# A change to a kernel

A Trainium2 kernel in raw Bass. Each change is traced through the code before it is run; then its result is given, and at the end why.

## The inputs

From the reference program:

~~~python
kernel_name = 'mk_early_fusion_embed_d2_tok_img768_r4_f64e65'
~~~

The reference program's inputs, by name, type and shape:

~~~text
x: float32 [8, 2, 128, 128]
x_txt: int32 [8, 128]
mask_BS_i2_0: int32 [8, 128]
L0_tok_proj_w: float32 [192, 512]
L0_tok_proj_b: float32 [192]
L0_tok_pos_emb: float32 [1, 64, 192]
L0_txt_token_table: float32 [8000, 192]
L0_txt_segm_table: float32 [3, 192]
L0_attn_W_biv: float32 [192, 192]
L0_attn_b_biv: float32 [192]
L0_attn_W_decay: float32 [1, 192]
L0_attn_b_decay: float32 [1]
L0_attn_W_in: float32 [192, 192]
L0_attn_b_in: float32 [192]
L0_ffn_router_w: float32 [192, 8]
L0_ffn_router_b: float32 [8]
L0_ffn_w1: float32 [8, 192, 288]
L0_ffn_b1: float32 [8, 288]
L0_ffn_w2: float32 [8, 288, 192]
L0_ffn_b2: float32 [8, 192]
L1_attn_qkv_w: float32 [576, 192]
L1_attn_proj_w: float32 [192, 192]
L1_attn_proj_b: float32 [192]
L1_ffn_ln_gamma: float32 [192]
L1_ffn_ln_beta: float32 [192]
L1_ffn_router_w: float32 [192, 8]
L1_ffn_w1: float32 [8, 192, 768]
L1_ffn_w2: float32 [8, 768, 192]
~~~

## The kernel

This version passes the check below. Parts that the changes do not touch are left out, as marked.

~~~python
from contextlib import ExitStack
import numpy as np
import concourse.bass as bass
from concourse import mybir
F32 = mybir.dt.float32
BF16 = mybir.dt.bfloat16
I32 = mybir.dt.int32
U32 = mybir.dt.uint32
ALU = mybir.AluOpType
ACT = mybir.ActivationFunctionType
AX = mybir.AxisListType.X
P = 128
B, NPATCH, NTXT, D = 8, 64, 128, 192
T = NPATCH + NTXT
NTOK = B * T
NJ = NTOK // P
NPJ = B * NPATCH // P
KC = 96
NK = D // KC
PD = 512
VOCAB, NSEG = 8000, 3
NB = D // 3
NCH = 4
NE = 8
TOPK = 2
NA = TOPK * NJ
NT = NTOK * TOPK // P + NE - 1
HID0, HID1 = 288, 768
HC0, HC1 = 96, 128
NK3 = D // 64
HALF1 = HID1 // 2
W1R = NK3 * HALF1
NH, HD = 12, 16
ROWS = NTOK + P
NPAD = 8
OROWS = NTOK + NPAD * P
EPS = 1e-5
TCH = 64
NCHUNK = T // TCH
PBLK = (8,) * 7
PAIRS = sum(PBLK)
PAIR0 = T - 2 * PAIRS
# ... lines 43 to 48 stand in the diff
MAGIC = 1.5 * 2.0 ** 23
C_ID, C_IOTA, C_MASK = 0, P, 2 * P
KV = KC + KC // HD
C_THR = C_MASK + KV
C_RST = C_THR + NJ
C_TOK = C_RST + NE * NJ
C_PAD = C_TOK + NA
C_PADQ = C_PAD + 1
C_EPS, C_HPI, C_PART, C_MAGIC = C_PADQ + 32, C_PADQ + 33, C_PADQ + 34, C_PADQ + 35
C_EPS2 = C_MAGIC + 2
C_TOK1 = C_EPS2 + 1
C_LAND = C_TOK1 + NA
C_PAD1 = C_LAND + 32
# ... lines 62 to 68 stand in the diff
DL = D + NE
WKV = D + DL
def build(nc, x, out):
    ctx = ExitStack()
    with ctx:
        def sb(name, shape, dt=F32):
            return ctx.enter_context(nc.sbuf_tensor(name, shape, dt))
        def sem(name):
            return ctx.enter_context(nc.semaphore(name))
        class Chain:
            def __init__(self, eng, s):
                self.eng, self.sem, self.n = eng, s, 0
            def __call__(self, ins):
                self.n += 1
                ins.then_inc(self.sem, 1)
                self.eng.wait_ge(self.sem, self.n)
        DX = D + 64
        D2 = DX + TOPK
        xd = [nc.dram_tensor(f"xn_rows{l}", [ROWS, w], F32, kind="Internal").ap() for l, w in enumerate((D, D2))]
        ybuf = nc.dram_tensor("expert_rows", [NT * P, D], F32, kind="Internal").ap()
        con = sb("con", [P, NCONST])
        ident = con[:, C_ID:C_ID + P]
        iota = con[:, C_IOTA:C_IOTA + P]
        sinpos = sb("sinpos", [P, D])
        segid = sb("segid", [NSEG, 2])
        bp = sb("bp", [P, 2, D])
        h = sb("h", [P, NJ, D])
        xn = sb("xn", [P, NJ, D])
        a1 = sb("a1", [P, NJ, D])
        xT = sb("xT", [P, NK, NTOK])
        st = sb("st", [P, NJ, 6])
        mv = sb("mv", [P, NJ, 2])
        std = sb("std", [P, NJ])
        rstd = sb("rstd", [P, NJ])
        nmr = sb("nmr", [P, NJ])
        ids = sb("ids", [P, B], I32)
        ids2 = sb("ids2", [P, B], I32)
        segt = sb("segt", [NSEG, D])
        wst = sb("wst", [KC + 1, NK, 4, P])
        rw0 = sb("rw0", [KC + 1, NK, NE])
# ... lines 109 to 135 left out
        slf = sb("slf", [P, 4, NA])
        sli = sb("sli", [P, 3, NA], I32)
        iotab = sb("iotab", [P, P], BF16)
        colb = sb("colb", [P, NA], BF16)
        tileb = sb("tileb", [P, NA], BF16)
# ... lines 141 to 194 left out
        comp = [of_pairs(a1f, sum(PBLK[:b]), n) for b, n in enumerate(PBLK[:6])]
# ... lines 196 to 229 left out
        oneA = reg3[:, 0:NA * P // 2].bitcast(BF16).rearrange("p (a r) -> p a r", a=NA)
# ... lines 231 to 235 left out
        oneT = reg3[:, NA * P // 2:NA * (P + 32) // 2].bitcast(BF16).rearrange("p (a q) -> p a q", a=NA)
        oneB = a1[:, :, :].rearrange("p j n -> p (j n)")[:, 0:NA * NV * 16].bitcast(BF16).rearrange(
            "p (a v q) -> p a v q", a=NA, v=NV)
# ... lines 239 to 245 left out
        ys = a1[:, 0:YRING, :]
        NPAIR = NJ // 2
        NBP = B // 2
        psum = ctx.enter_context(nc.psum_tensor("bank", [P, 8 * 512], F32))
        bank = [psum[:, 512 * i:512 * (i + 1)] for i in range(8)]
        two_banks = [psum[:, 1024 * i:1024 * (i + 1)].rearrange("p (s c) -> p s c", s=2) for i in range(4)]
        ld_con = sem("ld_con"); ld_con1 = sem("ld_con1"); ld_segid = sem("ld_segid"); warm_ready = sem("warm_ready"); ld_lab = sem("ld_lab"); ld_ids = sem("ld_ids"); ld_seg = sem("ld_seg")
        ld_patch = sem("ld_patch"); ld_half = [sem(f"ld_half{q}") for q in range(2)]
        ld_pos = sem("ld_pos"); ld_sin = sem("ld_sin"); ld_wst = sem("ld_wst")
        ld_ffn0 = sem("ld_ffn0"); ld_attn = sem("ld_attn"); ld_ffn1 = sem("ld_ffn1"); ld_rt = sem("ld_rt")
        zero_ready = sem("zero_ready"); zero_done = sem("zero_done");
        ids_ready = sem("ids_ready"); ohl_ready = sem("ohl_ready")
        gath = [sem(f"gath{q}") for q in range(4)]
        patch_mm = sem("patch_mm"); seg_mm = sem("seg_mm"); tok_mm = sem("tok_mm")
        ones_ready = sem("ones_ready")
        dve_self = sem("dve_self"); act_self = sem("act_self"); pool_self = sem("pool_self")
        scan_self = [sem("scan_self_a"), sem("scan_self_b")]
        ring_ready = sem("ring_ready"); hist_copied = sem("hist_copied")
        term_ready = sem("term_ready"); pair_mm = sem("pair_mm"); pair_ready = sem("pair_ready")
        odd_ready = sem("odd_ready"); odd_mult = sem("odd_mult")
        var_ready = sem("var_ready"); std_ready = sem("std_ready"); rstd_ready = sem("rstd_ready")
        xn_ready = sem("xn_ready"); xn5_ready = sem("xn5_ready")
        xt_psum = sem("xt_psum"); xT_ready = sem("xT_ready")
        h_ready = sem("h_ready")
        proj_mm = sem("proj_mm"); ev_act = sem("ev_act"); ev_dve = sem("ev_dve")
        sq_ready = sem("sq_ready"); th2_ready = sem("th2_ready"); th_ready = sem("th_ready")
        rk_ready = sem("rk_ready"); turns_ready = sem("turns_ready"); y_ready = sem("y_ready")
        trig_ready = sem("trig_ready"); seg_ev = sem("seg_ev")
        m_ready = sem("m_ready"); cs_ready = sem("cs_ready"); w2_ready = sem("w2_ready"); rd_ready = sem("rd_ready"); neg_ready = sem("neg_ready"); twice_ready = sem("twice_ready")
        q0_ready = sem("q0_ready"); v_ready = sem("v_ready"); vv_ready = sem("vv_ready"); qk_ready = sem("qk_ready")
        sqv_ready = sem("sqv_ready"); asm_mm = sem("asm_mm"); sin_ready = sem("sin_ready"); ld_idw = sem("ld_idw"); base_ready = sem("base_ready"); off_ev = sem("off_ev"); diag_ev = sem("diag_ev"); ev_biv = sem("ev_biv")
        back_mm = sem("back_mm")
        xd_written = sem("xd_written")
        sums_mm = sem("sums_mm"); rsum_ready = sem("rsum_ready"); h_added = sem("h_added"); lg_mm = sem("lg_mm"); ex_in = sem("ex_in"); ex_out = sem("ex_out"); msk_ready = sem("msk_ready")
        rank_mm = sem("rank_mm"); oneB_ready = sem("oneB_ready"); one_ready = sem("one_ready")
        gate_ready = sem("gate_ready")
        slot_ready = sem("slot_ready"); oneP_ready = sem("oneP_ready"); oneS_ready = sem("oneS_ready")
        inv_mm = sem("inv_mm")
        route_done = sem("route_done"); land_ready = sem("land_ready"); turn_come = sem("turn_come")
        xs_ready = [sem(f"xs_ready{s}") for s in range(RING)]
        scat = [sem(f"scat{s}") for s in range(YRING)]
        tx_mm = sem("tx_mm"); tx_ev = sem("tx_ev"); g1_mm = sem("g1_mm"); act_done = sem("act_done")
# ... lines 288 to 294 stand in the diff
        st_mm = sem("st_mm"); st_ev = sem("st_ev"); nd_mm = sem("nd_mm"); att_ready = sem("att_ready")
        at_mm = sem("at_mm"); at_ev = sem("at_ev")
        res_done = sem("res_done"); l3_ev = sem("l3_ev")
        pr_mm = sem("pr_mm"); stored = sem("stored")
        block = ctx.enter_context(nc.Block())
        SLOTS = 32
        NGRP = T // SLOTS
        ring = [bank[2 + b][:, :].rearrange("p (t a c) -> p t a c", a=NCH, c=4) for b in range(2)]
        def slot(i):
            g, s = divmod((i - 1) % (2 * SLOTS), SLOTS)
            return ring[g][:, s]
        LG_BANK = 6
        X_BANKS = (0, 2)
        Y_BANKS = ((6, 7), (0, 1))
        TB = (0, 1, 4, 5)
        ND_BANK = [(6, 7), (6, 7), (6, 7), (2, 3)]
        PR_BANK = [(6, 7), (6, 7), (6, 7), (4, 5)]
        Q_PAIRS = ((0, 2), (2, 2), (4, 1), (5, 1))
        NAACT, NAP = 10, (13, 12)
        biv0 = psum[:, 2 * 512:2 * 512 + 3 * U].rearrange("p (c a t) -> p c a t", c=3, a=NCH)
        dec0 = psum[:, 4 * 512 + 3 * U:6 * 512].rearrange("p (a t) -> p a t", a=NCH)
        inj0 = psum[:, 4 * 512:4 * 512 + 3 * U].rearrange("p (c a t) -> p c a t", c=3, a=NCH)
        BIV_BANK, DEC_BANK, INJ_BANK = (6, 7, 0), 1, (4, 5, 6)
        RECIP_AT = 18
        XT_BASE = {1: 0, 2: NPAIR, 3: NPAIR + 2}
        def trio(i):
            return [i, NPJ + 2 * i, NPJ + 2 * i + 1]
        GROUPS = {1: [list(range(4 * g, 4 * g + 4)) for g in range(3)],
                  2: [list(range(NPJ)), list(range(NPJ, NJ))]}
        ORDER = [j for i in range(NBP) for j in trio(i)]
        GROUPS[3] = [ORDER[2 * n:2 * n + 2] for n in range(NPAIR)]
        LN_BASE = {1: 0, 2: 3, 3: 5, 4: 5 + NPAIR}
        GROUPS[4] = [trio(i) for i in range(NBP)]
        def ln_sem(n, g):
            return LN_BASE[n] + g + 1
        def ln_cols(n, g):
            if n == 2:
                return slice(GROUPS[2][g][0], GROUPS[2][g][-1] + 1)
            m = len(GROUPS[n][0])
            return slice(m * g, m * g + m)
# ... lines 335 to 343 left out
        def theta2(ns, eng, link, c):
            S = sets[c]
            eng.wait_ge(sq_ready, c + 1)
            link(ns.tensor_tensor(S.th[:, 0], S.sq[:, 0], S.sq[:, 1], ALU.add))
            ns.tensor_tensor(S.th[:, 0], S.th[:, 0], S.sq[:, 2], ALU.add).then_inc(th2_ready, 1)
        def squares_of(act, c):
            nc.scalar.activation(sets[c].sq, chunk(biv, c) if c else biv0, ACT.Square).then_inc(sq_ready, 1)
        def theta_of(act, c):
            S = sets[c]
            act.wait_ge(th2_ready, c + 1)
            nc.scalar.activation(S.th[:, 1], S.th[:, 0], ACT.Sqrt, scale=0.25).then_inc(th_ready, 1)
        def root_of(act, c):
            act.wait_ge(twice_ready, 1)
            nc.scalar.activation(sets[c].rd[:, 0], chunk(dec, c), ACT.Sqrt).then_inc(rd_ready, 1)
        def turns_of(act, link, c):
            S = sets[c]
            act.wait_ge(th_ready, c + 1)
            link(nc.scalar.activation(S.yy[:, 0], S.th[:, 1], ACT.Identity, bias=con[:, C_MAGIC:C_MAGIC + 1],
                                      scale=float(1.0 / np.pi)))
            link(nc.scalar.activation(S.yy[:, 0], S.yy[:, 0], ACT.Identity, bias=con[:, C_MAGIC + 1:C_MAGIC + 2]))
            nc.scalar.activation(S.nn[:, 0], S.yy[:, 0], ACT.Copy, scale=-C1)
            nc.scalar.activation(S.nn[:, 1], S.yy[:, 0], ACT.Copy, scale=-C2).then_inc(turns_ready, 1)
        def trig_of(act, link, c):
            sine_of(act, c)
            cosine_of(act, link, c)
        def sine_of(act, c):
            S = sets[c]
            act.wait_ge(y_ready, c + 1)
            nc.scalar.activation(S.trig[:, 0], S.yy[:, 0], ACT.Sin).then_inc(sin_ready, 1)
        def cosine_of(act, link, c):
            S = sets[c]
            link(nc.scalar.activation(S.trig[:, 1], S.yy[:, 0], ACT.Abs))
            nc.scalar.activation(S.trig[:, 2], S.trig[:, 1], ACT.Sin, bias=con[:, C_HPI:C_HPI + 1],
                                 scale=-1.0).then_inc(trig_ready, 1)
        def recip_of(dve, V, link, c):
            S = sets[c]
            dve.wait_ge(th_ready, c + 1)
            link(V.tensor_scalar(S.rk[:, 0], S.th[:, 1], 2.0, 1e-8, ALU.mult, ALU.max))
            V.reciprocal(S.rk[:, 0], S.rk[:, 0]).then_inc(rk_ready, 1)
        def turns(l, i, ring):
# ... lines 384 to 390 stand in the diff
            for q in range(2):
                ts = slice(q * PD // 2, (q + 1) * PD // 2)
                sp.dma_start(patchT[:, :, ts], x["patchT"].rearrange("(k p) t -> p k t", p=P)[:, :, ts]
                             ).then_inc(ld_half[q], 16)
            sp.dma_start(bp[0:NPATCH, 0, :], x["pos"]).then_inc(ld_pos, 16)
            sp.dma_start(bp[NPATCH:P, 0, :], x["pos"]).then_inc(ld_pos, 16)
            sp.dma_start(bp[:, 1, :], x["projb"].partition_broadcast(P)).then_inc(ld_pos, 16)
            sp.dma_start(con[:, 0:NCON0], x["consts"][:, 0:NCON0]).then_inc(ld_con, 16)
            for k in range(NK):
                sp.dma_start(wst[0:KC, k, :, :], x["wst"][k * KC:(k + 1) * KC, :, :]).then_inc(ld_wst, 16)
            sp.dma_start(wst[KC:KC + 1, 1, :, :], x["wst_b"]).then_inc(ld_wst, 16)
            sp.wait_ge(gath[1], 32)
            sp.dma_start(con[:, NCON0:NCONST], x["consts"][:, NCON0:NCONST]).then_inc(ld_con1, 16)
            for k in range(NK):
                rows = slice(k * KC, (k + 1) * KC)
                sp.dma_start(rw0[0:KC, k, :], x["rw0"][rows, :]).then_inc(ld_rt, 16)
                sp.dma_start(rw1[0:KC, k, :], x["rw1"][rows, :]).then_inc(ld_rt, 16)
                sp.dma_start(prw[0:KC, k, 0:D], x["prT"][rows, :]).then_inc(ld_attn, 16)
            sp.dma_start(rw0[KC:KC + 1, 1, :], x["rb0"]).then_inc(ld_rt, 16)
            sp.dma_start(idw, x["idw"].rearrange("p (c w) -> p c w", c=3)).then_inc(ld_idw, 16)
            sp.dma_start(gb[:, :, :], x["gb"]).then_inc(ld_rt, 16)
            sp.dma_start(gb2[:, :, :], x["gb2"]).then_inc(ld_rt, 16)
            sp.dma_start(prw[KC:KC + 1, 1, 0:D], x["prb"]).then_inc(ld_attn, 16)
            sp.wait_ge(xn_ready, NJ)
            sp.wait_ge(zero_ready, 1)
            sp.dma_start(xd[0][NTOK:ROWS, :], zero).then_inc(zero_done, 16)
            sp.dma_start(xd[1][NTOK:ROWS, 0:D], zero).then_inc(zero_done, 16)
            sp.dma_start(xd[1][NTOK:ROWS, D:D2], zero[:, 0:D2 - D]).then_inc(zero_done, 16)
            sp.dma_start(out[NTOK:NTOK + P, :], zero).then_inc(zero_done, 16)
            for e in range(NE):
                sp.dma_start(w1a[0:KC, e, :, :], x["w1a"][e].rearrange("(k p) f -> p k f", p=KC)).then_inc(ld_ffn0, 16)
                sp.dma_start(w2a[0:KC, e, :, :], x["w2a"][e].rearrange("(c p) n -> p c n", p=KC)).then_inc(ld_ffn0, 16)
            sp.dma_start(w1a[KC:KC + 1, :, 1, :], x["b1a"].rearrange("(a e) f -> a e f", a=1)).then_inc(ld_ffn0, 16)
            sp.dma_start(w2a[KC:KC + 1, :, 2, :], x["b2a"].rearrange("(a e) n -> a e n", a=1)).then_inc(ld_ffn0, 16)
            for g in range(3):
                js = slice(4 * g, 4 * g + 4)
                sp.wait_ge(xn_ready, NJ + 4 * g + 4)
                sp.dma_start(tok_rows(xd[0])[:, js, :], xn[:, js, :]).then_inc(xd_written, 16)
            sp.dma_start(qkvw[:, 0, :], x["qkvT"][0:P, :]).then_inc(ld_attn, 16)
            sp.dma_start(qkvw[:, 1, :], x["qkvT"][D - P:D, :]).then_inc(ld_attn, 16)
# ... lines 431 to 433 left out
            for i in range(NT):
                sp.wait_ge(y_ev, i + 1)
                sp.dma_start(ybuf[i * P:(i + 1) * P, :], ys[:, i % YRING, :]).then_inc(y_st[i % YRING], 16)
# ... lines 437 to 460 left out
            wait_results(sp, scat)
        @block.gpsimd
        def _(pool):
# ... lines 464 to 512 left out
            for b, n in enumerate(PBLK):
                i0 = PAIR0 + 2 * sum(PBLK[:b])
                first, second = Mt[:, i0:i0 + 2 * n:2], Mt[:, i0 + 1:i0 + 2 * n:2]
                pool.wait_ge(m_ready, (i0 + 2 * n - 1) // TCH + 1)
                if b == 0:
                    pool.wait_ge(ev_act, 8)
                if b >= 2:
                    pool.wait_ge(pair_mm, b - 1)
                for k in range(3):
                    for r in range(3):
                        ins = nc.gpsimd.tensor_tensor(term[b % 2][k][:, 0:n, :, r, :],
                                                      second[:, :, :, r, k:k + 1].to_broadcast([P, n, NCH, 4]),
                                                      first[:, :, :, k, :], ALU.mult)
                    ins.then_inc(term_ready, 1)
            for first, end in zip(ODD, ODD[1:]):
                n, i0, i1 = end - first, PAIR0 + 2 * first, PAIR0 + 2 * end
                pool.wait_ge(hist_copied, (i1 - 2 - 1) // SLOTS + 1)
                for r in range(3):
                    ins = G.tensor_tensor(podd[:, 0:n, :, r, :], Mt[:, i0:i1:2, :, r, :], hist[:, i0:i1:2], ALU.mult)
                link(ins)
                link(G.tensor_tensor(podd[:, 0:n, :, :, 0:2], podd[:, 0:n, :, :, 0:2], podd[:, 0:n, :, :, 2:4], ALU.add))
                link(G.tensor_tensor(hist[:, i0 + 1:i1:2, :, 0:3], podd[:, 0:n, :, :, 0], podd[:, 0:n, :, :, 1], ALU.add))
            pool.sem_inc(odd_ready, 1)
            def route_share(l):
                G = nc.gpsimd
                pool.wait_ge(slot_ready, l + 1)
                for a in range(NAACT, NAP[l]):
                    G.tensor_scalar(oneA[:, a, :], iotab[:, :], slf[:, 2, a:a + 1], None,
                                    ALU.is_equal).then_inc(oneP_ready, 1)
            def gather(l, i):
                if i >= RING:
                    pool.wait_ge(tx_ev if l else tx_mm, l * NT + i - RING + 1)
                pool.indirect_dma_start(xs[:, i % RING, 0:(D, D2)[l]], None, xd[l],
                                        bass.IndirectOffsetOnAxis(ap=idxs[:, i:i + 1], axis=0)
                                        ).then_inc(xs_ready[i % RING], 16)
            def rows_written(l):
                pool.wait_ge(xd_written, 16 * (3, 16)[l])
                pool.wait_ge(zero_done, 16 * 4)
                pool.wait_ge(route_done, l + 1)
            def first_dma():
                rows_written(0)
                for i in range(NT):
                    gather(0, i)
# ... lines 556 to 575 stand in the diff
                ahead = RING + 2
                for i in range(ahead):
                    gather(1, i)
                pool.wait_ge(stored, 32)
                pool.wait_ge(land_ready, 1)
                for i in range(NT):
                    if i + ahead < NT:
                        gather(1, i + ahead)
                    write(i)
            route_share(0)
            first_dma()
            wait_results(pool, y_st)
            results_back(0)
            link(nc.gpsimd.memset(vb[:, :, KC:KV], 1.0))
# ... lines 590 to 595 stand in the diff
                pool.wait_ge(rstd_ready, ln_sem(4, i))
                link(nc.gpsimd.tensor_scalar(onep[:, c], rs2[:, 0, c], 1.0, None, ALU.add))
                pool.wait_ge(xn5_ready, 3 * i + 3)
                for n, j in enumerate(trio(i)):
                    q = 3 * i + n
                    ins = nc.gpsimd.tensor_scalar(h[:, j, :], h[:, j, :], onep[:, q:q + 1], nm2[:, 0, q:q + 1],
                                                  ALU.mult, ALU.add)
                ins.then_inc(res_done, 1)
            route_share(1)
            second_dma()
        @block.scalar
        def _(act):
            link = Chain(act, act_self)
            act.dma_start(ids[:, :], x["ids"]).then_inc(ld_ids, 16)
            act.dma_start(lab, x["labels"].partition_broadcast(NSEG)).then_inc(ld_lab, 16)
            act.dma_start(segid[:, :], x["consts"][0:NSEG, C_PART:C_PART + 2]).then_inc(ld_segid, 16)
            act.dma_start(segt[:, :], x["segm"]).then_inc(ld_seg, 16)
            act.dma_start(sinpos[:, :], x["sinpos"]).then_inc(ld_sin, 16)
            act.wait_ge(ld_con, 16)
            link(nc.scalar.activation(std[:, 0:1], con[:, C_EPS:C_EPS + 1], ACT.Sqrt))
            def ln_std(n, g):
                m = ln_sem(n, g)
                js = ln_cols(n, g)
                act.wait_ge(var_ready, m)
                if n == 4:
                    nc.scalar.activation(sd2[:, 1, js], mv[:, js, 1], ACT.Sqrt, bias=con[:, C_EPS2:C_EPS2 + 1],
                                         scale=1.0 + EPS)
                nc.scalar.activation(sd2[:, 0, js] if n == 4 else std[:, js], mv[:, js, 1], ACT.Sqrt,
                                     bias=con[:, C_EPS:C_EPS + 1]).then_inc(std_ready, 1)
            def ln_norm(n, g, src):
                act.wait_ge(rstd_ready, ln_sem(n, g))
                if n == 2 and g == 0:
                    for i in range(4):
                        last = nc.scalar.activation(nmr[:, i:i + 1], mv[:, i, 0:1], ACT.Identity, scale=rstd[:, i:i + 1])
                    link(last)
                    link(nc.scalar.activation(nmr[:, 0:4], nmr[:, 0:4], ACT.Copy, scale=-1.0))
                for j, i in zip(GROUPS[n][g], range(NJ)[ln_cols(n, g)]):
                    nc.scalar.activation(xn[:, i, :], src[:, j, :], ACT.Identity,
                                         bias=nmr[:, i:i + 1], scale=rstd[:, i:i + 1]).then_inc(xn_ready, 1)
            ln_std(1, 0)
# ... lines 636 to 649 left out
            def xt_evac(q):
                act.wait_ge(xt_psum, q + 1)
                col = 256 * (q % NPAIR)
                nc.scalar.activation(xT[0:KC, :, col:col + 256],
                                     bank[q % 2][0:KC, :].rearrange("p (k t) -> p k t", k=NK),
                                     ACT.Copy).then_inc(xT_ready, 1)
# ... lines 656 to 761 left out
            xt_evac(NPAIR)
            xt_evac(NPAIR + 1)
# ... lines 764 to 784 left out
            def experts(l, func, hid):
                def nonlin(i, p):
                    act.wait_ge(g1_mm, l * NT + i + 1)
# ... lines 788 to 800 left out
                def copy_w2(i, p, e):
                    if i >= 2:
                        act.wait_ge(g2_mm, l * NT + i - 1)
# ... lines 804 to 816 left out
                for i in range(NT):
                    if l and i + 2 < NT:
                        e = copy_w1(i + 2, i % 2)
                    if i + 1 < NT:
                        nonlin(i + 1, (i + 1) % 2)
                    if l and i + 2 < NT:
# ... lines 823 to 834 left out
            def xt3_evac(q):
                act.wait_ge(xt_psum, XT_BASE[3] + q + 1)
                nc.scalar.activation(xT3[:, q, :], bank[q % 2][:, 0:3 * P], ACT.Copy).then_inc(xT_ready, 1)
# ... lines 838 to 895 left out
        def _(dve):
# ... lines 897 to 935 left out
            def xt_evac_pair(n, q):
                dve.wait_ge(xt_psum, XT_BASE[n] + q + 1)
                V.tensor_copy(xT[0:KC, :, 256 * q:256 * q + 256],
                              bank[q % 2][0:KC, :].rearrange("p (k t) -> p k t", k=NK)).then_inc(xT_ready, 1)
# ... lines 940 to 971 left out
            V.tensor_copy(colb[:, :], con[:, C_TOK:C_TOK + NA])
# ... lines 973 to 1028 left out
            def pair_steps(b):
                dve.wait_ge(pair_ready, b + 1)
                for i in range(PBLK[b]):
                    p = sum(PBLK[:b]) + i
# ... lines 1033 to 1085 left out
            def route(l):
# ... lines 1087 to 1167 left out
                bq = [P, NA, 32]
# ... lines 1169 to 1173 left out
                for a in range(NAP[l], NA):
# ... lines 1175 to 1194 left out
                    dve.sem_inc(route_done, 1)
                    V.tensor_scalar(sel[:, 1, :], slot_v, float(NTOK + 1), None, ALU.is_ge)
                    link(V.tensor_scalar(sel[:, 0, :], slot_v, float(NTOK + 1), None, ALU.is_lt))
                    link(V.scalar_tensor_tensor(out=pad, in0=slot_v, scalar=0.0, in1=con[:, C_PAD1:C_PAD1 + 32],
                                                op0=ALU.is_equal, op1=ALU.mult))
                    link(V.tensor_tensor(idx2[:, :], idxs[:, :], pad, ALU.add))
                    same = etf[:, 1, 1:32]
                    link(V.tensor_tensor(same, etf[:, 0, 1:32], etf[:, 0, 0:31], ALU.is_equal))
                    link(V.scalar_tensor_tensor(out=same, in0=etf[:, 0, 1:32], scalar=float(NE), in1=same,
                                                op0=ALU.is_ge, op1=ALU.max))
                    V.scalar_tensor_tensor(out=land[:, 1:32], in0=same, scalar=-16.0, in1=con[0:1, C_LAND + 1:C_LAND + 32],
                                           op0=ALU.mult, op1=ALU.add).then_inc(land_ready, 1)
            def experts(l, hid, hc):
                nhc = hid // hc
                def evac_x(i, p):
                    dve.wait_ge(tx_mm, l * NT + i + 1)
                    if l == 0:
                        src = bank[p][:, 0:2 * P].rearrange("p (k t) -> p k t", k=NK)
                        V.tensor_copy(xTs[0:KC, p, :, :], src[0:KC]).then_inc(tx_ev, 1)
                    else:
                        dst = xT64[:, p, :, :].rearrange("p k (s t) -> p k s t", s=2)
                        src = two_banks[X_BANKS[i == 1]]
                        row = xs[:, i % RING, DX:D2]
                        link(V.tensor_tensor(gs[:, i:i + 1], row[:, 0:1], sel[:, 0, i:i + 1], ALU.mult))
                        V.scalar_tensor_tensor(out=gs[:, i:i + 1], in0=row[:, 1:2], scalar=sel[:, 1, i:i + 1],
                                               in1=gs[:, i:i + 1], op0=ALU.mult, op1=ALU.add)
                        for k in range(NK3):
                            ins = V.tensor_scalar(dst[:, k], src[:, :, 64 * k:64 * k + 64], gb2[:, 0, k:k + 1],
                                                  gb2[:, 1, k:k + 1], ALU.mult, ALU.add)
                        ins.then_inc(tx_ev, 1)
                def copy_w(i, p):
                    e = dve.value_load(et[0:1, i:i + 1], min_val=0, max_val=NE - 1)
                    V.tensor_copy(w1r[:, p, 0:W1R // 2],
                                  w1b.rearrange("p e f -> p (e f)")[:, bass.ds(e * W1R, W1R // 2)]
                                  ).then_inc(w1r_dve, 1)
                def evac_h(i, p):
                    dve.wait_ge(th_mm, l * NT + i + 1)
                    V.tensor_copy(hTs[0:hc, p, 0:nhc * P], bank[4 + p][0:hc, 0:nhc * P]).then_inc(th_ev, 1)
                def evac_y(i):
# ... lines 1234 to 1240 stand in the diff
                        y0, y1 = (bank[b][:, 0:D] for b in Y_BANKS[i == NT - 1])
                        link(V.tensor_scalar(ys[:, s, :], y0, gs[:, i:i + 1], None, ALU.mult))
                        V.scalar_tensor_tensor(out=ys[:, s, :], in0=y1, scalar=gs[:, i:i + 1],
                                               in1=ys[:, s, :], op0=ALU.mult, op1=ALU.add).then_inc(y_ev, 1)
                if l:
                    dve.wait_ge(ld_ffn1, 16 * 4 * NE)
                for p in range(2):
                    if l:
                        copy_w(p, p)
                    evac_x(p, p)
                if l == 0:
                    evac_x(2, 0)
                    for i in range(NT):
                        if i + 3 < NT:
                            evac_x(i + 3, (i + 1) % 2)
                        evac_h(i, i % 2)
                        if i >= 1:
                            evac_y(i - 1)
                    evac_y(NT - 1)
                    return
                for i in range(NT):
                    if i + 2 < NT:
                        evac_x(i + 2, i % 2)
                        copy_w(i + 2, i % 2)
                    evac_y(i)
            route(0)
            V.memset(hTs[KC:KC + 1, :, 0:3 * P], 1.0)
            experts(0, HID0, HC0)
            V.tensor_scalar(xTs[0:KC, 0, 0, :], con[0:KC, C_ONE:C_ONE + P], gb[:, 1, 0:1], None, ALU.mult)
            V.tensor_scalar(xTs[0:KC, 0, 1, :], con[0:KC, C_ONE:C_ONE + P], gb[:, 1, 1:2], None, ALU.mult)
            for k in range(NK):
                V.tensor_scalar(xTs[0:KC, 1, k, :], con[0:KC, C_ONE:C_ONE + P], gb[:, 2, k:k + 1], None, ALU.mult)
                V.tensor_scalar(rwg[:, k, :], rw1[0:KC, k, :], gb[:, 0, k:k + 1], None, ALU.mult)
            dve.wait_ge(ld_attn, 16 * 8)
            for v in range(3):
                ins = V.tensor_scalar(qkvw[:, v, 3 * D:3 * D + NE], qkvw[:, v, 3 * D:3 * D + NE],
                                      qkvw[:, v, WQ - 1:WQ], None, ALU.mult)
            ins.then_inc(bb_ready, 1)
            V.tensor_copy(colb[:, :], con[:, C_TOK1:C_TOK1 + NA])
            dve.wait_ge(bias_mm, 1)
            V.tensor_copy(rsum[:, :, :], bank[7][:, 0:2 * NE].rearrange("p (v e) -> p v e", v=2))
# ... lines 1282 to 1288 stand in the diff
                        ins = V.scalar_tensor_tensor(out=h[:, j, :], in0=y[:, q, :], scalar=gate[:, k, j:j + 1],
                                                     in1=h[:, j, :], op0=ALU.mult, op1=ALU.add)
                    link(ins)
                ln_start(3, n, h)
            def k_evac(n):
                dve.wait_ge(kv_mm, n + 1)
                V.tensor_scalar(kb[:, 2 * n:2 * n + 2, :], two_banks[1][:, :, 0:D],
                                0.0, float(HD) ** -0.5, ALU.max, ALU.add).then_inc(k_ev, 1)
            def q_evac(c):
                first, r = Q_PAIRS[c]
                dve.wait_ge(q_mm, c + 1)
                qv = qT[:, :, 256 * first:256 * (first + r)].rearrange("p m (r a t) -> p m r a t", r=r, a=2)
                for a in range(2):
                    V.tensor_scalar(qv[:, :, :, a],
                                    bank[4 + a][0:KC, 0:2 * r * P].rearrange("p (m r t) -> p m r t", m=2, r=r),
                                    0.0, float(HD) ** -0.5, ALU.max, ALU.add).then_inc(q_ev, 1)
            def state(i):
                dve.wait_ge(st_mm, i + 1)
                if i >= 2:
                    dve.wait_ge(nd_mm, i - 1)
                for a in range(2):
                    ins = V.tensor_tensor(kvm[:, i % 2, 2 * a:2 * a + 2],
                                          bank[4 + a][0:KC, 0:2 * KV].rearrange("p (g n) -> p g n", g=NK),
                                          con[0:KC, C_MASK:C_MASK + KV].unsqueeze(1).to_broadcast([KC, NK, KV]),
                                          ALU.mult)
                ins.then_inc(st_ev, 1)
            def ratio(i):
                dve.wait_ge(nd_mm, i + 1)
                b0, b1 = (bank[n] for n in ND_BANK[i])
                txt = b0[:, 0:4 * KV].rearrange("p (a n) -> p a n", a=4)
                pat = b1[:, 0:2 * KV].rearrange("p (a n) -> p a n", a=2)
                hg = KC // HD
                zz = z[:, :, :].rearrange("p j (a n) -> p (j a) n", n=hg)
                V.tensor_scalar(zz[:, 2:6], txt[:, :, KC:KV], 1e-6, None, ALU.add)
                link(V.tensor_scalar(zz[:, 0:2], pat[:, :, KC:KV], 1e-6, None, ALU.add))
                link(V.reciprocal(z[:, :, :], z[:, :, :]))
                t = 3 * i
                for lo, n, ps, dst in ((0, 2, pat, att[:, t:t + 1, :]), (2, 4, txt, att[:, t + 1:t + 3, :])):
                    V.tensor_tensor(dst.rearrange("p j (a n e) -> p (j a) n e", n=hg, e=HD),
                                    ps[:, :, 0:KC].rearrange("p a (n e) -> p a n e", e=HD),
# ... lines 1329 to 1432 left out
        def _(pe):
# ... lines 1434 to 1466 left out
            def t_pair(n, q):
                m = XT_BASE[n]
# ... lines 1469 to 1474 left out
                if m + q >= 2:
                    pe.wait_ge(xT_ready, m + q - 1)
# ... lines 1477 to 1481 left out
            def logits():
                pe.wait_ge(pair_ready, len(PBLK))
                pe.wait_ge(xT_ready, XT_BASE[2] + 2)
# ... lines 1485 to 1489 left out
            def ranks(l):
# ... lines 1491 to 1498 left out
                order = [*range(NAACT, NAP[l]), *range(half), *range(NAP[l], NA), *range(half, NAACT)]
                keep_busy((16, 14)[l], 2)
                pe.wait_ge(oneB_ready, l + 1)
                for n, a in enumerate(order):
# ... lines 1503 to 1506 left out
                    else:
                        pe.wait_ge(one_ready, l * (NA - NAP[0]) + a - NAP[l] + 1)
                    ins = MM(bank[6][:, 0:NV * 32], oneA[:, a, :],
                             oneB[:, a, 0:NV, :].rearrange("p v q -> p (v q)"),
                             start=(n == 0), stop=(n == NA - 1))
                ins.then_inc(inv_mm, 1)
                keep_busy((24, 16)[l], 7)
            def experts(l, hid, hc, w1, w2, biased):
# ... lines 1515 to 1520 left out
                def t_x(i):
                    s = i % RING
                    pe.wait_ge(xs_ready[s], 16 * (turns(l, i, RING) + 1))
# ... lines 1524 to 1527 left out
                    else:
                        if i >= 2:
                            pe.wait_ge(tx_ev, NT + (i if i > 2 else 1))
# ... lines 1531 to 1539 left out
                def g1(i, p, e):
                    pe.wait_ge(tx_ev, l * NT + i + 1)
# ... lines 1542 to 1560 left out
                def t_h(i, p):
                    pe.wait_ge(act_done, l * NT + i + 1)
# ... lines 1563 to 1565 left out
                def g2(i, p, e):
                    if l == 0:
                        pe.wait_ge(th_ev, i + 1)
                    else:
                        pe.wait_ge(act_done, NT + i + 1)
                        pe.wait_ge(w2r_act, i + 1)
                    if l:
                        if i < NT - 1:
                            pe.wait_ge(y_ev, NT + i)
                    elif i >= 2:
                        pe.wait_ge(y_ev, i - 1)
                    for c in range(nhc):
# ... lines 1578 to 1583 left out
                        for a in range(2):
                            rs = slice(64 * a, 64 * a + 64)
                            ins = MM(bank[Y_BANKS[i == NT - 1][a]][:, 0:D], hT2[rs, p, c * P:(c + 1) * P],
# ... lines 1587 to 1592 left out
                if l == 0:
# ... lines 1594 to 1599 left out
                    for i in range(NT):
                        if i + 2 < NT:
                            e.append(expert_of(i + 2))
                        if i + 3 < NT:
                            t_x(i + 3)
                        t_h(i, i % 2)
                        if i + 2 < NT:
# ... lines 1607 to 1609 left out
                    g2(NT - 1, (NT - 1) % 2, e[NT - 1])
# ... lines 1611 to 1614 left out
                for i in range(NT):
                    if i + 2 < NT:
                        t_x(i + 2)
                    if i + 1 < NT:
# ... lines 1619 to 1635 left out
            pe.wait_ge(xT_ready, 2)
# ... lines 1637 to 1651 left out
            pe.wait_ge(xT_ready, NPAIR)
# ... lines 1653 to 1676 left out
            def pair_sums(b):
                n, i0 = PBLK[b], PAIR0 + 2 * sum(PBLK[:b])
# ... lines 1679 to 1728 left out
            pair_sums(1)
            t_pair(2, 0)
            t_pair(2, 1)
            for b in range(2, len(PBLK)):
                pair_sums(b)
            pe.wait_ge(xT_ready, XT_BASE[2] + 2)
            pe.wait_ge(pair_ready, 5)
            pe.wait_ge(base_ready, 1)
            def by_component(ch):
                return bank[TB[ch]][:, 0:3 * LW].rearrange("p (c w) -> p c w", c=3)
            for ch in range(NCH):
                for f in range(2):
                    MM(by_component(ch)[:, :, 64 * f:64 * f + 64], ident,
                       h[:, NPJ + ch + 4 * f, :].rearrange("p (n c) -> p c n", c=3), start=(f == 0), stop=False)
                MM(by_component(ch)[:, :, P:LW], ident, basew[:, ch], start=False, stop=False)
            pe.wait_ge(pair_ready, 7)
            keep_busy(5, 7)
            logits()
            keep_busy(5, 7)
            pe.wait_ge(ld_idw, 16)
            pe.wait_ge(odd_ready, 2)
            pe.wait_ge(hist_copied, NGRP)
            for ch in range(NCH):
                for c in range(3):
                    ins = MM(by_component(ch)[:, c, :], hist[:, NPATCH + 1:T + 1, ch, c], idw[:, c, :],
                             start=False, stop=(c == 2))
                ins.then_inc(back_mm, 1)
            ranks(0)
            experts(0, HID0, HC0, w1a, w2a, True)
            pe.wait_ge(bb_ready, 1)
            pe.wait_ge(ld_attn, 16 * 8)
            for v in range(3):
                for k in range(NK):
                    lhs = (con[0:KC, C_ONE:C_ONE + P], xTs[0:KC, 0, k, :], xTs[0:KC, 1, k, :])[v]
                    MM(bank[7][:, v * NE:(v + 1) * NE], lhs, (rw1 if v == 1 else rwg)[0:KC, k, :],
                       start=(k == 0), stop=(k == NK - 1))
            for m in range(NK):
                for k in range(NK):
                    ins = MM(bank[7][0:KC, (3 + m) * NE:(4 + m) * NE], prn[:, k, m * KC:(m + 1) * KC], rwg[:, k, :],
# ... lines 1768 to 1774 stand in the diff
                pe.wait_ge(xT_ready, XT_BASE[3] + n - 1)
                if attended:
                    pe.wait_ge(at_ev, 2 * attended)
                two = xn[:, 2 * n:2 * n + 2, :].rearrange("p j n -> p (j n)")
                for v in range(3):
                    ins = nc.tensor.transpose(bank[n % 2][:, v * P:(v + 1) * P], two[:, v * P:(v + 1) * P], ident)
                ins.then_inc(xt_psum, 1)
            def kv_mms(n):
                pe.wait_ge(xT_ready, XT_BASE[3] + n + 1)
                if n:
                    pe.wait_ge(k_ev, n)
                    pe.wait_ge(v_ev, n)
                for a in range(2):
                    MM(bank[2 + a][:, 0:WKV], xT3[:, n, 2 * a * P:(2 * a + 1) * P], qkvw[:, a, D:D + WKV],
                       start=True, stop=False)
                for a in range(2):
                    rs = slice(64 * a, 64 * a + 64)
                    ins = MM(bank[2 + a][:, 0:WKV], xT3[rs, n, P:2 * P], qkvw[rs, 2, D:D + WKV],
                             start=False, stop=True)
                ins.then_inc(kv_mm, 1)
            def q_mms(c):
                first, r = Q_PAIRS[c]
                pairs = slice(first, first + r)
                if c:
                    pe.wait_ge(st_ev, c)
                def half(m):
                    return slice(m * r * P, (m + 1) * r * P)
                for m in range(2):
                    for a in range(2):
                        MM(bank[4 + a][0:KC, half(m)], qkvw[:, a, m * KC:(m + 1) * KC],
                           xT3[:, pairs, 2 * a * P:(2 * a + 1) * P], start=(m == 0), stop=False)
                for m in range(2):
                    for a in range(2):
                        rs = slice(64 * a, 64 * a + 64)
                        ins = MM(bank[4 + a][0:KC, half(m)], qkvw[rs, 2, m * KC:(m + 1) * KC],
                                 xT3[rs, pairs, P:2 * P], start=False, stop=(m == 1))
                ins.then_inc(q_mm, 1)
            def sums(i):
                pe.wait_ge(att_ones, 1)
# ... lines 1814 to 1828 left out
            def numden(i):
# ... lines 1830 to 1834 left out
                else:
                    pe.wait_ge(k_ev, NPAIR)
                    pe.wait_ge(v_ev, NPAIR)
# ... lines 1838 to 1856 left out
            def t_att(i):
                pe.wait_ge(att_ready, 2 * i + 2)
                pe.wait_ge(xT_ready, XT_BASE[3] + min(NPAIR, 4 + 2 * i))
# ... lines 1860 to 1917 left out
def constants():
# ... lines 1919 to 1929 left out
    c[:, C_TOK:C_TOK + NA] = P * np.arange(NA)[None, :]
    c[:, C_PAD] = NTOK + 1 + p
    c[:, C_PADQ:C_PADQ + 32] = TOPK * NTOK + 1 + P * np.arange(32)[None, :] + p[:, None]
    c[:, C_LAND:C_LAND + 32] = np.array(LANDED)[None, :]
# ... lines 1934 to 1941 left out
    c[:, C_TOK1:C_TOK1 + NA] = P * np.concatenate([order, NJ + order])[None, :]
# ... lines 1943 to 1984 left out
    be = a["L1_ffn_ln_beta"].reshape(NK, KC).T
# ... lines 1986 to 2002 left out
~~~

## The check

Each version is built for the chip and then run in the instruction-level simulator with its race detector on. The run must end, and the outputs must be finite and agree with the reference within bounds. A version can fail by a data race, a semaphore race, a deadlock, NaN or inf, wrong values, a read of memory that it has not written, or a refusal by the build. The simulator fills memory that was never written with NaN and refuses most reads of bytes that still belong to an earlier tile. The race detector takes semaphore waits and drains, with what follows from them, as order. Queue order serves between TensorE's matmuls and transposes, except in the row-tile case below; on another engine it does not order a compute instruction's write after an earlier compute instruction's read, whatever the distance. It also counts as data races, when nothing orders them, two engines on one PSUM bank and 32-partition quadrant, reads included; two matmuls from different row tiles of one tiling mode into one bank and quadrant; and two Pool instructions in which different Q7 cores both read or both write the same 16 partitions, the cores being counted from each operand's start partition. A wait on an engine's compute instruction covers its earlier compute instructions. Most reads of SBUF or PSUM bytes last written under another tensor's name are refused, padding included.

## Change 1, to the kernel above

~~~diff
--- before.py
+++ after.py
@@ -43,6 +43,7 @@
 RING = 4
 NWARM = 12
 YRING = 8
+SCAT0 = 2 * NA // (2 * YRING)
 NV = 2
 C1 = 3.140625
 C2 = np.pi - C1
@@ -62,7 +63,7 @@
 NCON0 = C_PAD1 + 32
 C_TRI, C_ONE = NCON0, NCON0 + P
 NCONST = NCON0 + 2 * P
-LANDED = [16 * ((i - 1) // YRING + 1) if i else 16
+LANDED = [16 * (SCAT0 + (i - 1) // YRING + 1) if i else 16
           for i in range(32)]
 LAND = (min(LANDED[1:]) - 16, max(LANDED))
 WQ = 3 * D + NE + 1
@@ -288,7 +289,6 @@
         w1r_act = sem("w1r_act"); w2r_act = sem("w2r_act"); w1r_dve = sem("w1r_dve")
         th_mm = sem("th_mm"); th_ev = sem("th_ev"); g2_mm = sem("g2_mm"); y_ev = sem("y_ev")
         y_st = [sem(f"y_st{s}") for s in range(YRING)]
-        acc_ld = [sem(f"acc_ld{g}") for g in range(NPAIR)]
         att_ones = sem("att_ones"); base1_ready = sem("base1_ready"); pr_read = sem("pr_read")
         kv_mm = sem("kv_mm"); k_ev = sem("k_ev"); v_ev = sem("v_ev"); q_mm = sem("q_mm"); q_ev = sem("q_ev")
         bb_ready = sem("bb_ready"); bias_mm = sem("bias_mm"); rwg_ready = sem("rwg_ready")
@@ -384,7 +384,7 @@
             return l * sum(1 for n in range(NT) if n % ring == i % ring) + i // ring
         def wait_results(eng, done):
             for s in range(YRING):
-                eng.wait_ge(done[s], 16 * sum(1 for i in range(NT) if i % YRING == s))
+                eng.wait_ge(done[s], 16 * (sum(1 for i in range(NT) if i % YRING == s) + (0 if done is y_st else SCAT0)))
         @block.sync
         def _(sp):
             sp.dma_start(projT, x["projT"].rearrange("(k p) n -> p k n", p=P)).then_inc(ld_patch, 16)
@@ -556,20 +556,20 @@
             def results_back(n):
                 for q in (2 * n, 2 * n + 1):
                     for k, buf in enumerate((xn, a1)):
-                        a = k * NJ + ORDER[q]
+                        a, g = k * NJ + ORDER[q], 2 * q + k
                         pool.indirect_dma_start(buf[:, q, :], None, ybuf,
                                                 bass.IndirectOffsetOnAxis(ap=sli[:, 0, a:a + 1], axis=0)
-                                                ).then_inc(acc_ld[n], 16)
+                                                ).then_inc(scat[g % YRING], 16)
             def second_dma():
                 def write(i):
                     pool.wait_ge(y_ev, NT + i + 1)
                     if i == 1:
-                        pool.wait_ge(scat[0], 16 * (turns(0, 0, YRING) + 1))
+                        pool.wait_ge(scat[0], 16 * (SCAT0 + 1))
                     if i >= 2:
                         landed = pool.value_load(land[0:1, i:i + 1], min_val=LAND[0], max_val=LAND[1])
                         pool.wait_ge(scat[(i - 1) % YRING], landed)
                         pool.sem_inc(turn_come, 1)
-                        pool.wait_ge(scat[(i - 2) % YRING], 16 * (turns(0, i - 2, YRING) + 1))
+                        pool.wait_ge(scat[(i - 2) % YRING], 16 * (SCAT0 + turns(0, i - 2, YRING) + 1))
                     pool.indirect_dma_start(out, bass.IndirectOffsetOnAxis(ap=idx2[:, i:i + 1], axis=0),
                                             ys[:, i % YRING, :], None, compute_op=ALU.add).then_inc(scat[i % YRING], 16)
                 rows_written(1)
@@ -590,6 +590,7 @@
             results_back(1)
             nc.gpsimd.memset(attT[KC:KC + 1, 1, :], 1.0).then_inc(att_ones, 1)
             for n in range(2, NPAIR):
+                pool.wait_ge(xT_ready, XT_BASE[3] + n - 1)
                 results_back(n)
             for i in range(NBP):
                 c = slice(3 * i, 3 * i + 3)
@@ -1234,7 +1235,7 @@
                     s = i % YRING
                     dve.wait_ge(g2_mm, l * NT + i + 1)
                     if i >= YRING:
-                        dve.wait_ge((y_st, scat)[l][s], 16 * turns(0, i, YRING))
+                        dve.wait_ge((y_st, scat)[l][s], 16 * (turns(0, i, YRING) + l * SCAT0))
                     if l == 0:
                         V.tensor_copy(ys[:, s, :], bank[6 + i % 2][:, 0:D]).then_inc(y_ev, 1)
                     else:
@@ -1282,7 +1283,8 @@
             V.tensor_copy(prw[0:KC, :, D:DL], bank[7][0:KC, 3 * NE:5 * NE].rearrange("p (m e) -> p m e", m=NK))
             V.tensor_copy(prw[KC:KC + 1, 1, D:DL], bank[7][KC:KC + 1, 2 * NE:3 * NE]).then_inc(rwg_ready, 1)
             def rows_back(n):
-                dve.wait_ge(acc_ld[n], 16 * 4)
+                for g in range(4 * n, 4 * n + 4):
+                    dve.wait_ge(scat[g % YRING], 16 * (g // YRING + 1))
                 for k, y in ((0, xn), (1, a1)):
                     for q in (2 * n, 2 * n + 1):
                         j = ORDER[q]
@@ -1768,7 +1770,7 @@
                              start=(k == 0), stop=(k == NK - 1))
             ins.then_inc(bias_mm, 1)
             keep_busy(18, 6)
-            pe.wait_ge(acc_ld[0], 16 * 4)
+            pe.wait_ge(scat[3], 16)
             keep_busy(12, 6)
             def rows_t(n, attended):
                 pe.wait_ge(xn_ready, 2 * NJ + 2 * n + 2)
~~~

### Trace

1. The hunks in order:
   - `SCAT0 = 2 * NA // (2 * YRING)` is a new constant.
   - `LANDED` gains `SCAT0`, which changes constants in `con` and the bounds `LAND`.
   - The `acc_ld` semaphores are removed.
   - `wait_results` adds `SCAT0` unless `done is y_st`.
   - `results_back` increments `scat[g % YRING]` with `g = 2 * q + k`.
   - `second_dma` shifts its two fixed thresholds on `scat`.
   - Pool gains `pool.wait_ge(xT_ready, XT_BASE[3] + n - 1)` before `results_back(n)`, n from 2.
   - `evac_y` adds `l * SCAT0`.
   - `rows_back` waits on four `scat` semaphores.
   - PE waits on `scat[3]` for 16 in place of `acc_ld[0]` for 64.

2. Constants. NTOK = 1536, NJ = 12, NA = 24, NT = 24 + 7 = 31, NPAIR = 6. SCAT0 = 48 // 16 = 3. `results_back` issues 6 x 2 x 2 = 24 gathers, with g = 0..23 over 8 semaphores, so each gets exactly three, worth 48. The offset agrees for every slot. `SCAT0` stands after NA and YRING and before `LANDED`, so the names resolve.

3. Mapping of g. In `results_back(n)`, q = 2n, 2n+1 and k = 0, 1 give g = 4n..4n+3. The consumer loops over `range(4 * n, 4 * n + 4)` with threshold `16 * (g // YRING + 1)`.
   - n=0: scat[0..3] >= 16.
   - n=1: scat[4..7] >= 16.
   - n=2: scat[0..3] >= 32.
   - n=5: g = 20..23, scat[4..7] >= 48.
   
   Each wait covers the DMA that fills the rows read, both xn and a1.

4. Can gathers g and g+8 be in flight together on one semaphore? The Trainium skill's DMA page warns that two DMAs in flight on one semaphore let a wait pass on a mixture of engine completions. `results_back(0)` and `(1)` use disjoint slots 0..3 and 4..7. `results_back(2)` reuses 0..3 after `xT_ready` >= 8 + 1 = 9. XT_BASE[3] is 6 + 2 = 8, and `xt3_evac(0)` waits for `xt_psum` >= 9 before its increment. That psum comes from `rows_t(0)`, which waits for `xn_ready` >= 26, the norm of pair 0. The norm waits for `rstd_ready`, which follows `ln_start(3, 0, h)` inside `rows_back(0)`, after its waits on scat[0..3]. So g=0..3 have landed, and DVE's waits on 16 are past, before g=8..11 are issued.

5. Middle and last trips:
   - n=3 waits for 10: evac of pair 1, after `rows_back(1)` took scat[4..7] at 16.
   - n=4 waits for 11: pair 2, after scat[0..3] at 32.
   - n=5 waits for 12: pair 3, after scat[4..7] at 32.
   
   The off-by-one question closes on the index: pair n-2 is exactly the previous user of the slots, and 8 + (n-2) + 1 is the printed threshold.

6. Does the new Pool wait close a cycle? For n=2 Pool needs `xt3_evac(0)`. It needs PE at `rows_t(0)`, ACT's norm of pair 0 and DVE's `rows_back(0)`. Those need `results_back(0)`, already issued. The ones in `vb` and `attT` are set before the wait, so `att_ones` is not withheld. PE's `rows_t(2)` carries the same threshold 9, and two banks alternate through `n % 2`, so PE has the same two-pair lead. A cycle would need ACT to take group 2 of norm 3 before `xt3_evac(0)`, or DVE to run `rows_back(2)` before finishing rstd of group 0. Those call orders are in left-out lines. Nothing printed places them so; this remains the open risk.

7. PE's wait: `pe.wait_ge(scat[3], 16)`. Only g=3 can bring it to 16 first, since g=11 is issued after `xt3_evac(0)`, which follows PE's `rows_t(0)` after this wait. It no longer waits on the semaphores of g=0..2. Does PE read those rows directly? What follows is `keep_busy(12, 6)`, then `rows_t`, which waits on `xn_ready`, reached through DVE and ACT. That printed wait, not the `scat[3]` one, orders the reads.

8. First scatters. Can `write(0)` on scat[0] overlap g=16? Pool waits before it on `rstd_ready` of every `ln_sem(4, i)` and on `xn5_ready`, all downstream of h from each `rows_back`. Those took every scat at 48. So the scatters begin from 48 on each slot, and no older wait on these semaphores is pending.

9. `second_dma` values.
   - i=1: scat[0] >= 64, reached only by `write(0)`.
   - i=2: LANDED[2] = 16 * (3 + 0 + 1) = 64 on scat[1], or 48 when the factor -16 applies; 48 is already met and skips the wait for tile 1 as intended. Then scat[0] >= 64.
   - i=9: LANDED = 16 * (3 + 1 + 1) = 80 on scat[0], which is write 8; scat[7] >= 64 is write 7.
   - i=30: 29 // 8 = 3, so 112 on scat[5], the fourth scatter there; scat[4] >= 112 is write 28.

10. Bounds: `LAND` = (64 - 16, 112) = (48, 112), with LANDED[31] = 16 * 7 = 112. Element 0 stays 16, but `land[:, 1:32]` reads from `C_LAND + 1` and the value load starts at i=2, so 16 is never loaded. Every loadable value lies within the bounds. The table is written into `con` from the same `LANDED`.

11. Are two scatters on one slot in flight together? `write(8)` on scat[0] comes after `write(2)` waited for tile 0, at i=2. In general tile i-8 is waited for long before tile i, through the i-2 wait.

12. `evac_y`, l=1: i=8 waits for scat[0] >= 16 * (1 + 3) = 64, `write(0)` landed, before ys slot 0 is overwritten. i=30: slot 6, 16 * (3 + 3) = 96, the third scatter (22). With l=0 the addend is 0 on `y_st`, 16 at i=8. Right in both layers.

13. `wait_results`: the Pool call passes `y_st`, the same list object, addend 0. SP's call with `scat` asks 16 * (4 + 3) = 112 on slots 0..6 and 16 * (3 + 3) = 96 on slot 7. Both equal the totals, so it ends and covers the last scatter.

14. Removed block: all printed uses of `acc_ld` (declaration, increment, DVE wait, PE wait) are replaced. A use in left-out lines cannot be checked. No operand's engine, shape or memory changes.

15. Weighing. Thresholds, table and totals all agree with three prior gathers per slot, and slot reuse is guarded. The riskiest new access is the gather g=8..11 sharing scat[0..3] with g=0..3; `pool.wait_ge(xT_ready, XT_BASE[3] + n - 1)` closes it. The residual doubt is a deadlock through unseen ACT or DVE ordering. The forecast is a pass.

Verdict before the run: it passes the check (chance of passing: 85 in 100).

### Result

The version passed the check.

## Why change 1 passed

A near version failed with a semaphore race:

~~~text
SemaphoreRace: Pool (I-585) increments semaphore 202:scat0 from 16 to 32 and is not ordered after DVE (I-4231)'s wait for it >= 16, which can be met by Pool (I-558) (incremented it to 16) and also by this update: on hardware the wait may pass after either.
~~~

From that version to this one:

~~~diff
--- before.py
+++ after.py
@@ -591,4 +591,5 @@
             nc.gpsimd.memset(attT[KC:KC + 1, 1, :], 1.0).then_inc(att_ones, 1)
             for n in range(2, NPAIR):
+                pool.wait_ge(xT_ready, XT_BASE[3] + n - 1)
                 results_back(n)
             for i in range(NBP):
~~~

Twenty-four gathers share eight semaphores, so `scat[g % YRING]` reuses `scat[0]` at g = 8, in `results_back(2)`. DVE waits for `scat[0]` >= 16 in `rows_back(0)`.

The near version lacks `pool.wait_ge(xT_ready, XT_BASE[3] + n - 1)`. Its message says Pool raises `scat0` from 16 to 32 unordered after DVE's wait for 16. By the code, the two Pool updates are likely g = 0 (I-558) and g = 8 (I-585).

With the line, n = 2 waits for `xT_ready` >= 9. `xt3_evac(0)` follows PE's `rows_t(0)`, which needs `xn_ready` >= 26. That norm needs the statistics of pair 0, started by `ln_start(3, n, h)` after DVE's waits. PE's `pe.wait_ge(scat[3], 16)` also precedes `rows_t`. Trips n = 3, 4, 5 wait for 10, 11, 12: always pair n - 2, the previous user of those slots.

The rule behind the message: an increment that a wait did not count must be ordered after the wait or after the increments that the wait counted. The DMA page of the Trainium skill gives the chip's reason: two DMAs in flight on one semaphore can fill the count together before the earlier has landed. A chip run of either version is not run.

The second phase holds through `SCAT0` = 3: each slot starts from 48.

The trace in hindsight. The forecast was right. Steps 4 and 5 decided it: they asked whether g and g + 8 can share a semaphore in flight, and closed it with the added wait. Step 6 left open a cycle through ACT and DVE call orders in left-out lines; the pass settles that this build does not deadlock. Step 14 left open an `acc_ld` use in left-out lines; the build settles that too. The norm order in step 4 leans partly on left-out ACT and DVE calls.

To carry over. When per-group DMA semaphores are folded into a shared ring, check that every wait on a slot's old count, or else the completion of the DMAs that it counts, is ordered before the next DMA on that slot is issued, and that later phases add the ring's accumulated offset.
